# Ternary-weight preparation split between Pool and Vector, and the tail reordered around the last feed-forward chunk with output matmuls issued by input half

A Trainium2 kernel in raw Bass, reviewed for correctness before it was run.

## The reference

~~~python
import numpy as np
import jax
import jax.numpy as jnp
def _softmax(x, axis=-1):
    return jax.nn.softmax(x, axis=axis)
def _gelu(x):
    return jax.nn.gelu(x, approximate=True)
def _silu(x):
    return jax.nn.silu(x)
def _sigmoid(x):
    return jax.nn.sigmoid(x)
def _layernorm(x, axis=-1, eps=1e-05):
    m = jnp.mean(x, axis=axis, keepdims=True)
    v = jnp.var(x, axis=axis, keepdims=True)
    return (x - m) / jnp.sqrt(v + eps)
def _scatter_add(tgt, idx, src, axis=0):
    return tgt.at[idx].add(src)
def _segment_sum(src, seg, n):
    return jax.ops.segment_sum(src, seg, n)
kernel_name = 'mk_prb_d1_jaxref_r4_a7c8ca'
def setup_inputs(seed: int=0):
    np.random.seed(seed)
    _w = jnp.asarray
    def _L0_attn_setup():
        import jax, jax.numpy as jnp
        import numpy as np
        B, T, D_IN, D_PROJ, D_OUT, MEM = (8, 512, 256, 256, 256, 40)
        def _fsmn_memory(p, memory_weights):
            M = memory_weights.shape[0] - 1
            b, t, d = p.shape
            rhs = memory_weights[1:][::-1].T[:, None, :]
            lhs = jnp.pad(p.transpose(0, 2, 1), ((0, 0), (0, 0), (M - 1, 0)))
            band = jax.lax.conv_general_dilated(lhs, rhs, window_strides=(1,), padding='VALID', feature_group_count=d, dimension_numbers=('NCH', 'OIH', 'NCH')).transpose(0, 2, 1)
            cs = jnp.cumsum(p, axis=1)
            band_sum = cs - jnp.pad(cs, ((0, 0), (M, 0), (0, 0)))[:, :t]
            total = cs[:, -1:]
            return band + memory_weights[0] * (total - band_sum)
        key = jax.random.key(seed)
        k1, k2, k3, k4 = jax.random.split(key, 4)
        x = jax.random.normal(k1, (B, T, D_IN), dtype=jnp.float32)
        lim1 = np.sqrt(6.0 / (D_IN + D_PROJ))
        lim2 = np.sqrt(6.0 / (D_PROJ + D_OUT))
        limm = np.sqrt(6.0 / (MEM + 1 + D_PROJ))
        W1 = jax.random.uniform(k2, (D_IN, D_PROJ), minval=-lim1, maxval=lim1, dtype=jnp.float32)
        W2 = jax.random.uniform(k3, (D_PROJ, D_OUT), minval=-lim2, maxval=lim2, dtype=jnp.float32)
        mw = jax.random.uniform(k4, (MEM + 1, D_PROJ), minval=-limm, maxval=limm, dtype=jnp.float32)
        mw = mw.at[0].set(0.0)
        bias1 = jnp.ones((D_PROJ,), dtype=jnp.float32)
        bias2 = jnp.ones((D_OUT,), dtype=jnp.float32)
        return {'input_data': x, 'W1': W1, 'bias1': bias1, 'W2': W2, 'bias2': bias2, 'memory_weights': mw}
    _L0_attn_in = _L0_attn_setup()
    def _L0_ffn_setup():
        import jax, jax.numpy as jnp
        import numpy as np
        THRESH_FACTOR = 0.7
        def ternary_quantize(w):
            delta = THRESH_FACTOR * jnp.mean(jnp.abs(w))
            return jnp.where(w > delta, 1.0, jnp.where(w < -delta, -1.0, 0.0)).astype(w.dtype)
        key = jax.random.key(seed)
        k1, k2, k3 = jax.random.split(key, 3)
        B, S, D_IN, D_OUT = (8, 1024, 256, 256)
        inp = {'input': jax.random.normal(k1, (B, S, D_IN), dtype=jnp.float32), 'weight': jax.random.normal(k2, (D_OUT, D_IN), dtype=jnp.float32) * (1.0 / np.sqrt(D_IN)), 'alpha': jnp.ones((1,), dtype=jnp.float32), 'bias': jax.random.normal(k3, (D_OUT,), dtype=jnp.float32) * (1.0 / np.sqrt(D_IN))}
        return inp
    _L0_ffn_in = _L0_ffn_setup()
    _d = {'L0_attn_input_data': _L0_attn_in['input_data'], 'L0_attn_W1': _L0_attn_in['W1'], 'L0_attn_bias1': _L0_attn_in['bias1'], 'L0_attn_W2': _L0_attn_in['W2'], 'L0_attn_bias2': _L0_attn_in['bias2'], 'L0_attn_memory_weights': _L0_attn_in['memory_weights'], 'L0_ffn_weight': _L0_ffn_in['weight'], 'L0_ffn_alpha': _L0_ffn_in['alpha'], 'L0_ffn_bias': _L0_ffn_in['bias']}
    _x0 = _d['L0_attn_input_data']
    _d['L0_attn_input_data'] = jax.random.normal(jax.random.fold_in(jax.random.key(seed), 1), (2, 2048, 256), dtype=_x0.dtype)
    del _x0
    return _d
def reference(L0_attn_input_data, L0_attn_W1, L0_attn_bias1, L0_attn_W2, L0_attn_bias2, L0_attn_memory_weights, L0_ffn_weight, L0_ffn_alpha, L0_ffn_bias):
    def _L0_attn_ref(input_data, W1, bias1, W2, bias2, memory_weights):
        import jax, jax.numpy as jnp
        import numpy as np
        B, T, D_IN, D_PROJ, D_OUT, MEM = (8, 512, 256, 256, 256, 40)
        def _fsmn_memory(p, memory_weights):
            M = memory_weights.shape[0] - 1
            b, t, d = p.shape
            rhs = memory_weights[1:][::-1].T[:, None, :]
            lhs = jnp.pad(p.transpose(0, 2, 1), ((0, 0), (0, 0), (M - 1, 0)))
            band = jax.lax.conv_general_dilated(lhs, rhs, window_strides=(1,), padding='VALID', feature_group_count=d, dimension_numbers=('NCH', 'OIH', 'NCH')).transpose(0, 2, 1)
            cs = jnp.cumsum(p, axis=1)
            band_sum = cs - jnp.pad(cs, ((0, 0), (M, 0), (0, 0)))[:, :t]
            total = cs[:, -1:]
            return band + memory_weights[0] * (total - band_sum)
        p = jnp.matmul(input_data, W1) + bias1
        p = _fsmn_memory(p, memory_weights)
        return jnp.matmul(p, W2) + bias2
    def _L0_ffn_ref(input, weight, alpha, bias):
        import jax, jax.numpy as jnp
        import numpy as np
        THRESH_FACTOR = 0.7
        def ternary_quantize(w):
            delta = THRESH_FACTOR * jnp.mean(jnp.abs(w))
            return jnp.where(w > delta, 1.0, jnp.where(w < -delta, -1.0, 0.0)).astype(w.dtype)
        w_ternary = ternary_quantize(weight)
        w_eff = w_ternary * alpha
        out = jnp.einsum('bsd,od->bso', input, w_eff) + bias
        return out
    x = L0_attn_input_data
    xn = _layernorm(x, axis=-1)
    x = x + _L0_attn_ref(xn, L0_attn_W1, L0_attn_bias1, L0_attn_W2, L0_attn_bias2, L0_attn_memory_weights) + _L0_ffn_ref(xn, L0_ffn_weight, L0_ffn_alpha, L0_ffn_bias)
    return x
_drawn_inputs = setup_inputs
def setup_inputs(seed=0):
    import zlib
    import numpy as np
    out = dict(_drawn_inputs(seed))
    spreads = {'L0_attn_bias1': (1.0, 0.6), 'L0_attn_bias2': (1.0, 0.6)}
    factors = {'L0_ffn_bias': 8.0}
    for name, (base, spread) in spreads.items():
        noise = np.random.default_rng([zlib.crc32(name.encode()), seed]).standard_normal(out[name].shape)
        drawn = base * np.exp(spread * noise) if base else spread * noise
        out[name] = jnp.asarray(drawn.astype(out[name].dtype))
    for name, factor in factors.items():
        out[name] = (out[name] * factor).astype(out[name].dtype)
    return out
~~~

## The kernel before

This version passed the check below.

~~~python
import concourse.bass as bass
from concourse import mybir
from contextlib import ExitStack
def fsmn_ternary_layer(nc, x_in, W1_in, b1_in, W2_in, b2_in, mw_in, w_in, alpha_in, bias_in,
                       ident_in, tapsum_in, out):
    f32 = mybir.dt.float32
    f32r = mybir.dt.float32r
    ALU = mybir.AluOpType
    ACT = mybir.ActivationFunctionType
    AX = mybir.AxisListType
    B, S, D = x_in.shape
    TAPS = mw_in.shape[0] - 1
    P = 128
    KH = D // P
    TILES = B * S // P
    CH = 4
    N = CH * P
    CHUNKS = TILES // CH
    CPB = CHUNKS // B
    L = 32
    Q = P // L
    NB = S // L
    LAGS = (TAPS + L - 2) // L + 1
    LEAD = LAGS - 1
    G = KH * L
    GS = 4
    SLOTS = 4
    USES = G // GS // SLOTS
    RUN = LAGS * L
    WROW = P
    assert L - 1 + RUN <= WROW
    C_TAPS, C_TAIL, C_SUM, C_MW0, C_B1, C_ALL = 0, TAPS, 2 * TAPS, 2 * TAPS + 1, 2 * TAPS + 2, 2 * TAPS + 3
    EPS = 1e-5
    WARM = 16
    FIRST = 3
    THRESH = 0.7 / (D * D)
    x_dram = x_in.rearrange("b (t p) c -> p (b t) c", p=P)
    out_dram = out.rearrange("b (t p) c -> p (b t) c", p=P)
    taps_dram = nc.dram_tensor("padded_taps", [Q, G, WROW], f32, kind="Internal")
    ctx = ExitStack()
    with ctx:
        def sb(name, shape, dt=f32):
            return ctx.enter_context(nc.sbuf_tensor(name, shape, dt))
        def sem(name):
            return ctx.enter_context(nc.semaphore(name))
        x = sb("x", [P, TILES, D])
        p = sb("p", [P, G, B, LEAD + NB])
        runs = sb("runs", [P, G, RUN])
        T = [sb(f"T{s}", [P, GS, LAGS, Q, L]) for s in range(SLOTS)]
        y = sb("y", [P, G, B * NB])
        yT0 = p[:, 0:L, :, :].rearrange("p g b n -> p (g b n)")[:, 0:B * S]
        yT1 = [sb(f"yT1_{j}", [P, N]) for j in range(2)]
        xn = [sb(f"xn{j}", [P, CH, D]) for j in range(2)]
        hi = [[sb(f"hi{j}{h}", [P, N], f32r) for h in range(KH)] for j in range(2)]
        lo = [[sb(f"lo{j}{h}", [P, N], f32r) for h in range(KH)] for j in range(2)]
        ffn = [sb(f"ffn{u}", [P, 2 * D]) for u in range(2)]
        stats = [sb(f"stats{j}", [P, CH, 6]) for j in range(2)]
        meanvar = [sb(f"meanvar{j}", [P, CH, 2]) for j in range(2)]
        var = [sb(f"var{j}", [P, CH]) for j in range(2)]
        std = [sb(f"std{j}", [P, CH]) for j in range(2)]
        rinv = [sb(f"rinv{j}", [P, CH]) for j in range(2)]
        newt = [sb(f"newt{j}", [P, CH]) for j in range(2)]
        newt2 = [sb(f"newt2{j}", [P, CH]) for j in range(2)]
        rstd = [sb(f"rstd{j}", [P, CH]) for j in range(2)]
        shift = [sb(f"shift{j}", [P, CH]) for j in range(2)]
        ident = sb("ident", [P, P])
        ones = sb("ones", [P, P])
        tapsum = sb("tapsum", [TAPS + 2, C_ALL])
        mw = sb("mw", [TAPS + 2, D])
        W1 = sb("W1", [P, KH, D])
        W2 = sb("W2", [P, KH, D])
        W1h, W1l = sb("W1h", [P, KH, D], f32r), sb("W1l", [P, KH, D], f32r)
        W2h, W2l = sb("W2h", [P, KH, D], f32r), sb("W2l", [P, KH, D], f32r)
        w, tern = (ffn[u][:, :].rearrange("p (h d) -> p h d", h=KH) for u in range(2))
        wneg = yT1[0][:, :].rearrange("p (h d) -> p h d", h=KH)
        wabs = sb("wabs", [P, 1])
        warm = sb("warm", [P, 1])
        wT = sb("wT", [P, KH, D], f32r)
        delta = sb("delta", [P, 2])
        alpha = sb("alpha", [P, 1])
        biases = sb("biases", [P, 2, D])
        taps = sb("taps", [P, KH, C_ALL])
        wpad = sb("wpad", [P, KH, WROW])
        xsums = sb("xsums", [P, KH, CHUNKS])
        xsum = sb("xsum", [P, KH, B])
        total = sb("total", [P, KH, B])
        b1sum = sb("b1sum", [P, KH])
        const = sb("const", [P, KH, B])
        constT = sb("constT", [P, KH, B, P])
        tail = sb("tail", [P, KH, TAPS])
        biasrow = sb("biasrow", [P, D])
        rows = sb("rows", [P, B, D])
        edge = sb("edge", [TAPS, D])
        def bank(name):
            return ctx.enter_context(nc.psum_tensor(name, [P, N], f32))
        xT_ps = [bank(f"xT_ps{h}") for h in range(KH)]
        pT_ps = [bank(f"pT_ps{h}") for h in range(KH)]
        o_ps = [bank(f"o_ps{u}") for u in range(2)]
        y_ps = [bank(f"y_ps{u}") for u in range(2)]
        out_ps = [xT_ps, o_ps]
        last_ps = y_ps[0][:, 0:D]
        x_loaded = [sem(f"x_loaded{k}") for k in range(CHUNKS)]
        x0_loaded = [sem(f"x0_loaded{u}") for u in range(2)]
        W1_loaded, ident_loaded, mw_loaded = sem("W1_loaded"), sem("ident_loaded"), sem("mw_loaded")
        w_loaded, W2_loaded, small_loaded = sem("w_loaded"), sem("W2_loaded"), sem("small_loaded")
        zeroed = sem("zeroed")
        taps_mm, taps_done, wpad_done, taps_stored = sem("taps_mm"), sem("taps_done"), sem("wpad_done"), sem("taps_stored")
        wabs_done, wsum_mm, delta_done, ndelta_done = sem("wabs_done"), sem("wsum_mm"), sem("delta_done"), sem("ndelta_done")
        wneg_done, tern_done, wT_mm, wT_done = sem("wneg_done"), sem("tern_done"), sem("wT_mm"), sem("wT_done")
        W1h_done, W1l_done, W2h_done, W2l_done = sem("W1h_done"), sem("W1l_done"), sem("W2h_done"), sem("W2l_done")
        runs_loaded = sem("runs_loaded")
        T_built = [sem(f"T_built{s}") for s in range(SLOTS)]
        stats_done, agg_done, var_done, std_done = sem("stats_done"), sem("agg_done"), sem("var_done"), sem("std_done")
        rinv_done, newt_done, newt2_done, rstd_done = sem("rinv_done"), sem("newt_done"), sem("newt2_done"), sem("rstd_done")
        shift_done, xn_done = sem("shift_done"), sem("xn_done")
        xn_first = [sem(f"xn_first{e}") for e in range(2)]
        xT_mm = [sem(f"xT_mm{h}") for h in range(KH)]
        hi_done = [sem(f"hi_done{h}") for h in range(KH)]
        lo_done = [sem(f"lo_done{h}") for h in range(KH)]
        pT_mm = [sem(f"pT_mm{h}") for h in range(KH)]
        p_done = [sem(f"p_done{h}") for h in range(KH)]
        o_mm = [sem(f"o_mm{u}") for u in range(2)]
        o_taken = [sem(f"o_taken{u}") for u in range(2)]
        ffn_added = [sem(f"ffn_added{u}") for u in range(2)]
        xsum_done, total_mm, const_a, const_done = sem("xsum_done"), sem("total_mm"), sem("const_a"), sem("const_done")
        constT_done, tail_done, rows_mm, edge_mm = sem("constT_done"), sem("tail_done"), sem("rows_mm"), sem("edge_mm")
        biasrow_done, rows_done, edge_done, rows_added, edge_added = (
            sem("biasrow_done"), sem("rows_done"), sem("edge_done"), sem("rows_added"), sem("edge_added"))
        y_mm = [sem(f"y_mm{u}") for u in range(2)]
        y_done = [sem(f"y_done{u}") for u in range(2)]
        yT0_done, yT1_done = sem("yT0_done"), sem("yT1_done")
        yhi_done = [sem(f"yhi_done{h}") for h in range(KH)]
        ylo_done = [sem(f"ylo_done{h}") for h in range(KH)]
        out_done = [sem(f"out_done{u}") for u in range(2)]
        out_stored = sem("out_stored")
        ds = bass.ds
        chunk_tiles = lambda k, first=0, count=CH: ds(k * CH + first, count)
        turn = lambda k: k + 2
        block = ctx.enter_context(nc.Block())
        def build_T(engine, s, q, use):
            rows_q = slice(q * L, (q + 1) * L)
            engine.tensor_copy(T[s][rows_q, :, :, q, :],
                               runs[rows_q, ds(use * (SLOTS * GS) + s * GS, GS), :].rearrange("p g (l j) -> p g l j", j=L)
                               ).then_inc(T_built[s], 1)
        @block.sync
        def _(sp):
            def load_x(k):
                sp.dma_start(x[:, k * CH:(k + 1) * CH, :], x_dram[:, k * CH:(k + 1) * CH, :]).then_inc(x_loaded[k], 16)
            for u in range(2):
                sp.dma_start(x[:, 2 * u:2 * u + 2, :], x_dram[:, 2 * u:2 * u + 2, :]).then_inc(x0_loaded[u], 16)
            sp.dma_start(W1[:, :, :], W1_in.rearrange("(h p) c -> p h c", p=P)).then_inc(W1_loaded, 16)
            sp.dma_start(ident[:, :], ident_in).then_inc(ident_loaded, 16)
            load_x(1)
            sp.dma_start(w, w_in.rearrange("(h p) d -> p h d", p=P)).then_inc(w_loaded, 16)
            sp.dma_start(mw[0:TAPS + 1, :], mw_in).then_inc(mw_loaded, 16)
            sp.dma_start(mw[TAPS + 1:TAPS + 2, :], b1_in.rearrange("(a c) -> a c", a=1)).then_inc(mw_loaded, 16)
            sp.dma_start(tapsum[:, :], tapsum_in).then_inc(mw_loaded, 16)
            load_x(2)
            sp.dma_start(alpha[:, :], alpha_in.partition_broadcast(P)).then_inc(small_loaded, 16)
            sp.dma_start(biases[:, 0, :], b2_in.partition_broadcast(P)).then_inc(small_loaded, 16)
            sp.dma_start(biases[:, 1, :], bias_in.partition_broadcast(P)).then_inc(small_loaded, 16)
            for k in range(3, CHUNKS // 2):
                load_x(k)
            sp.wait_ge(wpad_done, 1)
            for q in range(Q):
                sp.dma_start(taps_dram[q, :, :].rearrange("(h r) x -> r h x", h=KH),
                             wpad[q * L:(q + 1) * L, :, :]).then_inc(taps_stored, 16)
            for k in range(CHUNKS // 2, CHUNKS):
                load_x(k)
            sp.wait_ge(taps_stored, 16 * Q)
            for q in range(Q):
                sp.dma_start(runs[q * L:(q + 1) * L, :, :],
                             bass.AP(tensor=taps_dram, offset=q * G * WROW, ap=[[1, L], [WROW, G], [1, RUN]])
                             ).then_inc(runs_loaded, 16)
            sp.dma_start(W2[:, :, :], W2_in.rearrange("(h p) c -> p h c", p=P)).then_inc(W2_loaded, 16)
            def store(k, u):
                sp.wait_ge(out_done[u], k + 1)
                sp.dma_start(out_dram[:, chunk_tiles(k, 2 * u, 2), :], x[:, chunk_tiles(k, 2 * u, 2), :]
                             ).then_inc(out_stored, 16)
            with sp.Fori(0, CHUNKS - 1) as k:
                for u in range(2):
                    store(k, u)
            store(CHUNKS - 1, 0)
            for t in range(2):
                sp.wait_ge(out_done[1], CHUNKS + t)
                sp.dma_start(out_dram[:, TILES - 2 + t, :], x[:, TILES - 2 + t, :]).then_inc(out_stored, 16)
            sp.wait_ge(out_stored, 16 * (2 * CHUNKS + 1))
        @block.gpsimd
        def _(pool):
            nc.gpsimd.memset(ones[:, :], 1.0).then_inc(zeroed, 1)
            nc.gpsimd.memset(wpad[:, :, :], 0.0).then_inc(zeroed, 1)
            nc.gpsimd.memset(p[:, :, :, 0:LEAD], 0.0).then_inc(zeroed, 1)
            for s in range(SLOTS):
                if s == SLOTS - 1:
                    pool.wait_ge(W1h_done, 1)
                    nc.gpsimd.tensor_tensor(W1l[:, :, :], W1[:, :, :], W1h[:, :, :].bitcast(f32),
                                            ALU.subtract).then_inc(W1l_done, 1)
                nc.gpsimd.memset(T[s][:, :, :, :, :], 0.0).then_inc(zeroed, 1)
            pool.wait_ge(zeroed, 2)
            pool.wait_ge(taps_done, 1)
            nc.gpsimd.tensor_copy(wpad[:, :, L - 1:L - 1 + TAPS], taps[:, :, 0:TAPS]).then_inc(wpad_done, 1)
            pool.wait_ge(delta_done, 2)
            nc.gpsimd.tensor_scalar(wneg, w, delta[:, 1:2], None, ALU.is_lt).then_inc(wneg_done, 1)
            nc.gpsimd.tensor_scalar(tern, w, delta[:, 0:1], None, ALU.is_gt).then_inc(wneg_done, 1)
            pool.wait_ge(wneg_done, 2)
            nc.gpsimd.tensor_tensor(tern, tern, wneg, ALU.subtract).then_inc(tern_done, 1)
            pool.wait_ge(small_loaded, 16 * 3)
            nc.gpsimd.tensor_tensor(biasrow[:, :], biases[:, 0, :], biases[:, 1, :], ALU.add).then_inc(biasrow_done, 1)
            def add_ffn(k):
                for u in range(2):
                    pool.wait_ge(o_taken[u], k + 1)
                    at = x[:, chunk_tiles(k, 2 * u, 2), :]
                    nc.gpsimd.tensor_tensor(at, at, ffn[u][:, :].rearrange("p (t c) -> p t c", t=2),
                                            ALU.add).then_inc(ffn_added[u], 1)
            with pool.Fori(0, CHUNKS - 1) as k:
                add_ffn(k)
            pool.wait_ge(rows_done, 1)
            for b in range(B):
                with pool.Fori(0, 2 * CPB) as k:
                    at = x[:, ds(k * 2 + b * (2 * 2 * CPB), 2), :]
                    pool.wait_ge(ffn_added[1], CHUNKS - 1)
                    nc.gpsimd.tensor_tensor(at, at, rows[:, b:b + 1, :].to_broadcast([P, 2, D]),
                                            ALU.add).then_inc(rows_added, 1)
            pool.wait_ge(edge_done, 1)
            pool.wait_ge(rows_added, 2 * CHUNKS)
            for b in range(B):
                at = x[0:TAPS, b * CPB * CH, :]
                if b:
                    pool.wait_ge(edge_added, b)
                nc.gpsimd.tensor_tensor(at, at, edge[:, :], ALU.add).then_inc(edge_added, 1)
            pool.wait_ge(edge_added, B)
            def y_low(k, j):
                pool.wait_ge(yhi_done[0], k + 1)
                nc.gpsimd.tensor_tensor(lo[j][0][:, :], yT0[:, ds(k * N, N)], hi[j][0][:, :].bitcast(f32),
                                        ALU.subtract).then_inc(ylo_done[0], 1)
            for j in range(2):
                y_low(j, j)
            add_ffn(CHUNKS - 1)
            with pool.Fori(1, CHUNKS // 2) as i:
                for j in range(2):
                    y_low(2 * i + j, j)
        @block.scalar
        def _(act):
            def root(n, j, tiles=slice(0, CH)):
                act.wait_ge(var_done, n)
                nc.scalar.activation(std[j][:, tiles], var[j][:, tiles], ACT.Sqrt).then_inc(std_done, 1)
            def normalise_tile(k, j, t):
                return nc.scalar.activation(xn[j][:, t, :], x[:, k * CH + t, :], ACT.Identity,
                                            bias=shift[j][:, t:t + 1], scale=rstd[j][:, t:t + 1])
            def normalise(k, j, reused):
                act.wait_ge(shift_done, turn(k))
                if reused:
                    act.wait_ge(xT_mm[KH - 1], k - 1)
                for t in range(CH):
                    last = normalise_tile(k, j, t)
                last.then_inc(xn_done, 1)
            def x_high(k, j, reused):
                for h in range(KH):
                    act.wait_ge(xT_mm[h], k + 1)
                    if reused and h == 0:
                        act.wait_ge(o_mm[1], k - 1)
                    nc.scalar.activation(hi[j][h][:, :], xT_ps[h][:, :], ACT.Copy,
                                         accum_out=xsums[:, h, ds(k, 1)]).then_inc(hi_done[h], 1)
            def take_ffn(k):
                for u in range(2):
                    act.wait_ge(o_mm[u], k + 1)
                    act.wait_ge(ffn_added[u], k)
                    nc.scalar.activation(ffn[u][:, :], o_ps[u][:, :], ACT.Copy,
                                         scale=alpha[:, 0:1]).then_inc(o_taken[u], 1)
            act.wait_ge(zeroed, 1)
            nc.scalar.activation(warm[:, :], ones[:, 0:1], ACT.Sqrt)
            root(1, 0, slice(0, 2))
            act.wait_ge(W1_loaded, 16)
            nc.scalar.activation(W1h[:, :, :], W1[:, :, :], ACT.Copy).then_inc(W1h_done, 1)
            root(2, 0, slice(2, CH))
            def normalise_first(k, j):
                act.wait_ge(shift_done, turn(k) if k else 1)
                if k >= 2:
                    act.wait_ge(xT_mm[KH - 1], k - 1)
                for t in range(2):
                    normalise_tile(k, j, t).then_inc(xn_first[0], 1)
            normalise_first(0, 0)
            act.wait_ge(w_loaded, 16)
            nc.scalar.activation(wneg, w, ACT.Abs, accum_out=wabs[:, 0:1]).then_inc(wabs_done, 1)
            x_high(0, 0, False)
            root(turn(1), 1)
            normalise_first(1, 1)
            x_high(1, 1, False)
            act.wait_ge(wT_mm, 1)
            nc.scalar.activation(wT[:, :, :], y_ps[1][:, :].rearrange("p (h o) -> p h o", h=KH),
                                 ACT.Copy).then_inc(wT_done, 1)
            root(turn(2), 0)
            normalise_first(2, 0)
            act.wait_ge(small_loaded, 16 * 3)
            take_ffn(0)
            def first_phase(k, j, more=2):
                if more >= 2:
                    root(turn(k + 2), j)
                if more >= 1:
                    x_high(k + 1, 1 - j, True)
                if more >= 2:
                    normalise(k + 2, j, True)
                take_ffn(k)
            first_phase(1, 1)
            with act.Fori(1, CHUNKS // 2 - 1) as i:
                for j in range(2):
                    first_phase(2 * i + j, j)
            first_phase(CHUNKS - 2, 0, more=1)
            act.wait_ge(W2_loaded, 16)
            nc.scalar.activation(W2h[:, :, :], W2[:, :, :], ACT.Copy).then_inc(W2h_done, 1)
            def take_y(i, s):
                act.wait_ge(y_mm[s % 2], i * (SLOTS // 2) + s // 2 + 1)
                nc.scalar.activation(y[:, ds(i * (SLOTS * GS) + s * GS, GS), :],
                                     y_ps[s % 2][:, :].rearrange("p (g n) -> p g n", g=GS),
                                     ACT.Copy).then_inc(y_done[s % 2], 1)
            def y_high_first(k, j):
                act.wait_ge(o_mm[1], k + CHUNKS - 1)
                act.wait_ge(yT0_done, k + 1)
                nc.scalar.activation(hi[j][0][:, :], yT0[:, ds(k * N, N)], ACT.Copy).then_inc(yhi_done[0], 1)
            def y_high_second(k, j):
                act.wait_ge(yT1_done, k + 1)
                nc.scalar.activation(hi[j][1][:, :], yT1[j][:, :], ACT.Copy).then_inc(yhi_done[1], 1)
            with act.Fori(0, USES - 1) as i:
                for s in range(SLOTS):
                    take_y(i, s)
            for s in range(SLOTS):
                if s == 2:
                    y_high_first(0, 0)
                take_y(USES - 1, s)
            y_high_second(0, 0)
            take_ffn(CHUNKS - 1)
            y_high_first(1, 1)
            y_high_second(1, 1)
            with act.Fori(1, CHUNKS // 2) as i:
                for j in range(2):
                    y_high_first(2 * i + j, j)
                    y_high_second(2 * i + j, j)
        @block.vector
        def _(dve):
            V = nc.vector
            def tile_statistics(k, j, tiles):
                for t in tiles:
                    V.bn_stats(stats[j][:, t, :], x[:, k * CH + t, :]).then_inc(stats_done, 1)
            def aggregate(k, j, tiles):
                dve.wait_ge(stats_done, k * CH + tiles[-1] + 1)
                for t in tiles:
                    last = V.bn_aggr(meanvar[j][:, t, :], stats[j][:, t, :])
                last.then_inc(agg_done, 1)
            def variance(n, j, tiles=slice(0, CH)):
                dve.wait_ge(agg_done, n)
                V.tensor_scalar(var[j][:, tiles], meanvar[j][:, tiles, 1], EPS, None, ALU.add).then_inc(var_done, 1)
            def statistics(k, j):
                dve.wait_ge(x_loaded[k], 16)
                tile_statistics(k, j, range(CH))
                aggregate(k, j, range(CH))
                variance(turn(k), j)
            def invert(n, j, tiles=slice(0, CH)):
                dve.wait_ge(std_done, n)
                V.reciprocal(rinv[j][:, tiles], std[j][:, tiles]).then_inc(rinv_done, 1)
            def newton_a(n, j, tiles=slice(0, CH)):
                dve.wait_ge(rinv_done, n)
                V.scalar_tensor_tensor(newt[j][:, tiles], rinv[j][:, tiles], -0.5, rinv[j][:, tiles],
                                       ALU.mult, ALU.mult).then_inc(newt_done, 1)
            def newton_b(n, j, tiles=slice(0, CH)):
                dve.wait_ge(newt_done, n)
                V.tensor_tensor(newt2[j][:, tiles], newt[j][:, tiles], var[j][:, tiles], ALU.mult).then_inc(newt2_done, 1)
            def newton_c(n, j, tiles=slice(0, CH)):
                dve.wait_ge(newt2_done, n)
                V.scalar_tensor_tensor(rstd[j][:, tiles], newt2[j][:, tiles], 1.5, rinv[j][:, tiles],
                                       ALU.add, ALU.mult).then_inc(rstd_done, 1)
            def shifts(n, j, tiles=slice(0, CH)):
                dve.wait_ge(rstd_done, n)
                V.scalar_tensor_tensor(shift[j][:, tiles], meanvar[j][:, tiles, 0], -1.0, rstd[j][:, tiles],
                                       ALU.mult, ALU.mult).then_inc(shift_done, 1)
            def x_low(k, j, h):
                dve.wait_ge(hi_done[h], k + 1)
                V.tensor_tensor(lo[j][h][:, :], xT_ps[h][:, :], hi[j][h][:, :].bitcast(f32),
                                ALU.subtract).then_inc(lo_done[h], 1)
            def to_filter_layout(k, h):
                dve.wait_ge(pT_mm[h], k + 1)
                dst = p[:, h * L:(h + 1) * L, ds(k // CPB, 1), ds((k % CPB) * (N // L) + LEAD, N // L)]
                V.transpose(dst.rearrange("p r b n -> p (b n) r"),
                            pT_ps[h][:, :].rearrange("p (n i) -> p n i", i=L)[:, :, ::-1]).then_inc(p_done[h], 1)
            def normalise_rest(k, j):
                dve.wait_ge(shift_done, turn(k))
                if k >= 2:
                    dve.wait_ge(xT_mm[KH - 1], k - 1)
                for t in range(2, CH):
                    V.tensor_scalar(xn[j][:, t, :], x[:, k * CH + t, :], rstd[j][:, t:t + 1], shift[j][:, t:t + 1],
                                    ALU.mult, ALU.add).then_inc(xn_first[1], 1)
            a, b = slice(0, 2), slice(2, CH)
            dve.wait_ge(x0_loaded[0], 16)
            tile_statistics(0, 0, range(2))
            aggregate(0, 0, range(2))
            variance(1, 0, a)
            dve.wait_ge(x0_loaded[1], 16)
            tile_statistics(0, 0, range(2, CH))
            invert(1, 0, a)
            aggregate(0, 0, range(2, CH))
            newton_a(1, 0, a)
            variance(2, 0, b)
            newton_b(1, 0, a)
            newton_c(1, 0, a)
            shifts(1, 0, a)
            invert(2, 0, b)
            newton_a(2, 0, b)
            newton_b(2, 0, b)
            newton_c(2, 0, b)
            shifts(2, 0, b)
            normalise_rest(0, 0)
            def invert_fully(k, j):
                invert(turn(k), j)
                newton_a(turn(k), j)
                newton_b(turn(k), j)
                newton_c(turn(k), j)
                shifts(turn(k), j)
            statistics(1, 1)
            x_low(0, 0, 0)
            x_low(0, 0, 1)
            invert_fully(1, 1)
            normalise_rest(1, 1)
            dve.wait_ge(wsum_mm, 1)
            V.tensor_scalar(delta[:, 0:1], y_ps[1][:, 0:1], THRESH, None, ALU.mult).then_inc(delta_done, 1)
            V.tensor_scalar(delta[:, 1:2], y_ps[1][:, 0:1], -THRESH, None, ALU.mult).then_inc(delta_done, 1)
            dve.wait_ge(taps_mm, 1)
            V.tensor_copy(taps[:, :, :], y_ps[0][:, 0:KH * C_ALL].rearrange("p (h c) -> p h c", h=KH)).then_inc(taps_done, 1)
            to_filter_layout(0, 0)
            dve.wait_ge(x_loaded[2], 16)
            tile_statistics(2, 0, range(2))
            to_filter_layout(0, 1)
            x_low(1, 1, 0)
            x_low(1, 1, 1)
            tile_statistics(2, 0, range(2, CH))
            aggregate(2, 0, range(CH))
            variance(turn(2), 0)
            invert_fully(2, 0)
            normalise_rest(2, 0)
            def first_phase(k, j, more=2):
                if more >= 2:
                    statistics(k + 2, j)
                to_filter_layout(k, 0)
                if more >= 2:
                    invert(turn(k + 2), j)
                to_filter_layout(k, 1)
                if more >= 2:
                    newton_a(turn(k + 2), j)
                    newton_b(turn(k + 2), j)
                    newton_c(turn(k + 2), j)
                    shifts(turn(k + 2), j)
                if more >= 1:
                    x_low(k + 1, 1 - j, 0)
                    x_low(k + 1, 1 - j, 1)
            for k in range(1, CHUNKS - 2):
                first_phase(k, k % 2)
            dve.wait_ge(runs_loaded, 16 * Q)
            dve.wait_ge(zeroed, 3 + SLOTS)
            def build_slot(s, i):
                for q in range(Q):
                    build_T(V, s, q, i)
            build_slot(0, 0)
            first_phase(CHUNKS - 2, 0, more=1)
            build_slot(1, 0)
            V.tensor_reduce(xsum[:, :, :], xsums[:, :, :].rearrange("p h (b k) -> p h b k", b=B),
                            axis=AX.X, op=ALU.add).then_inc(xsum_done, 1)
            first_phase(CHUNKS - 1, 1, more=0)
            V.tensor_tensor(b1sum[:, :], taps[:, :, C_B1], taps[:, :, C_SUM], ALU.mult).then_inc(const_a, 1)
            for h in range(KH):
                last = V.tensor_scalar(tail[:, h, :], taps[:, h, C_TAIL:C_TAIL + TAPS], taps[:, h, C_B1:C_B1 + 1], None, ALU.mult)
            last.then_inc(tail_done, 1)
            dve.wait_ge(total_mm, 1)
            for h in range(KH):
                V.scalar_tensor_tensor(total[:, h, :], taps[:, h, C_B1:C_B1 + 1].to_broadcast([P, B]), float(S),
                                       xT_ps[0][:, B * h:B * h + B], ALU.mult, ALU.add).then_inc(const_a, 1)
            dve.wait_ge(const_a, 1 + KH)
            for h in range(KH):
                V.tensor_scalar(const[:, h, :], total[:, h, :], taps[:, h, C_MW0:C_MW0 + 1], b1sum[:, h:h + 1],
                                ALU.mult, ALU.add).then_inc(const_done, 1)
            dve.wait_ge(const_done, KH)
            V.tensor_copy(constT[:, :, :, :], const[:, :, :].unsqueeze(3).to_broadcast([P, KH, B, P])).then_inc(constT_done, 1)
            dve.wait_ge(rows_mm, 1)
            dve.wait_ge(biasrow_done, 1)
            for b in range(B):
                last = V.tensor_tensor(rows[:, b, :], xT_ps[1][:, b * D:(b + 1) * D], biasrow[:, :], ALU.add)
            last.then_inc(rows_done, 1)
            dve.wait_ge(edge_mm, 1)
            V.tensor_copy(edge[:, :], pT_ps[0][0:TAPS, 0:D]).then_inc(edge_done, 1)
            def from_filter_layout(dst, k, h):
                src = y[:, h * L:(h + 1) * L, ds(k * (N // L), N // L)].rearrange("p r n -> p n r")
                return V.transpose(dst.rearrange("p (n i) -> p n i", i=L), src)
            for s in range(2, SLOTS):
                build_slot(s, 0)
            def rebuild_slot(i, s):
                dve.wait_ge(y_mm[s % 2], (i - 1) * (SLOTS // 2) + s // 2 + 1)
                build_slot(s, i)
            assert USES // KH + 1 == USES - 1
            with dve.Fori(1, USES - 1) as i:
                for s in range(SLOTS):
                    rebuild_slot(i, s)
            dve.wait_ge(W2h_done, 1)
            V.tensor_tensor(W2l[:, :, :], W2[:, :, :], W2h[:, :, :].bitcast(f32), ALU.subtract).then_inc(W2l_done, 1)
            for u in range(2):
                dve.wait_ge(y_done[u], G // GS // KH // 2)
            for s in range(SLOTS):
                rebuild_slot(USES - 1, s)
                for k in range(s * CHUNKS // SLOTS, (s + 1) * CHUNKS // SLOTS):
                    from_filter_layout(yT0[:, ds(k * N, N)], k, 0).then_inc(yT0_done, 1)
            for u in range(2):
                dve.wait_ge(y_done[u], G // GS // 2)
            def y_transposed(k, j):
                if k >= 2:
                    dve.wait_ge(ylo_done[1], k - 1)
                from_filter_layout(yT1[j][:, :], k, 1).then_inc(yT1_done, 1)
            def y_low(k, j):
                dve.wait_ge(yhi_done[1], k + 1)
                V.tensor_tensor(lo[j][1][:, :], yT1[j][:, :], hi[j][1][:, :].bitcast(f32),
                                ALU.subtract).then_inc(ylo_done[1], 1)
            def finish(k, u):
                dve.wait_ge(o_mm[u], k + CHUNKS + 1)
                at = x[:, chunk_tiles(k, 2 * u, 2), :]
                V.tensor_tensor(at, out_ps[k % 2][u][:, :].rearrange("p (t c) -> p t c", t=2), at,
                                ALU.add).then_inc(out_done[u], 1)
            for k in range(2):
                y_transposed(k, k)
                y_low(k, k)
            y_transposed(2, 0)
            dve.wait_ge(rows_added, 2 * CHUNKS)
            dve.wait_ge(edge_added, B)
            for k in range(CHUNKS - 1):
                finish(k, 0)
                if k + 3 < CHUNKS:
                    y_transposed(k + 3, (k + 3) % 2)
                finish(k, 1)
                if k + 2 < CHUNKS:
                    y_low(k + 2, k % 2)
            for u in range(2):
                dve.wait_ge(ffn_added[u], CHUNKS)
            finish(CHUNKS - 1, 0)
            for t in range(2):
                dve.wait_ge(o_mm[1], 2 * CHUNKS + t)
                at = x[:, TILES - 2 + t, :]
                V.tensor_tensor(at, last_ps[:, :] if t else out_ps[(CHUNKS - 1) % 2][1][:, 0:D], at,
                                ALU.add).then_inc(out_done[1], 1)
        @block.tensor
        def _(pe):
            mm = nc.tensor.matmul
            def transposes(k, j):
                pe.wait_ge(xn_done, k - FIRST + 1)
                for h in range(KH):
                    pe.wait_ge(lo_done[h], k)
                    for t in range(CH):
                        last = nc.tensor.transpose(xT_ps[h][:, t * P:(t + 1) * P], xn[j][:, t, h * P:(h + 1) * P], ident[:, :])
                    last.then_inc(xT_mm[h], 1)
            def project(k, j, halves=range(KH)):
                for h in halves:
                    pe.wait_ge(p_done[h], k)
                    hs = slice(h * P, (h + 1) * P)
                    for d in range(KH):
                        if h == 0:
                            pe.wait_ge(hi_done[d], k + 1)
                        mm(pT_ps[h][:, :], W1h[:, d, hs], hi[j][d][:, :], start=(d == 0), stop=False)
                        mm(pT_ps[h][:, :], W1l[:, d, hs], hi[j][d][:, :], start=False, stop=False)
                    for d in range(KH):
                        if h == 0:
                            pe.wait_ge(lo_done[d], k + 1)
                        last = mm(pT_ps[h][:, :], W1h[:, d, hs], lo[j][d][:, :], start=False, stop=(d == KH - 1))
                    last.then_inc(pT_mm[h], 1)
            def feed_forward(k, j, pairs=range(2)):
                for u in pairs:
                    pe.wait_ge(o_taken[u], k)
                    for t in range(2):
                        cols = slice((2 * u + t) * P, (2 * u + t + 1) * P)
                        for d in range(KH):
                            mm(o_ps[u][:, t * D:(t + 1) * D], hi[j][d][:, cols], wT[:, d, :], start=(d == 0), stop=False)
                            last = mm(o_ps[u][:, t * D:(t + 1) * D], lo[j][d][:, cols], wT[:, d, :],
                                      start=False, stop=(d == KH - 1))
                    last.then_inc(o_mm[u], 1)
            pe.wait_ge(zeroed, 1)
            for _ in range(WARM):
                mm(y_ps[1][:, 0:P], ones[:, :], ones[:, :], start=True, stop=True)
            pe.wait_ge(ident_loaded, 16)
            def first_transposes(k, j):
                for t in (0, 2, 1, 3):
                    pe.wait_ge(xn_first[t // 2], 2 * k + t % 2 + 1)
                    for h in range(KH):
                        if t == 0 and k > 0:
                            pe.wait_ge(lo_done[h], k)
                        last = nc.tensor.transpose(xT_ps[h][:, t * P:(t + 1) * P], xn[j][:, t, h * P:(h + 1) * P], ident[:, :])
                        if t == CH - 1:
                            last.then_inc(xT_mm[h], 1)
            first_transposes(0, 0)
            pe.wait_ge(wabs_done, 1)
            mm(y_ps[1][:, 0:1], ones[:, :], wabs[:, :], start=True, stop=True).then_inc(wsum_mm, 1)
            pe.wait_ge(mw_loaded, 16 * 3)
            for h in range(KH):
                last = mm(y_ps[0][:, h * C_ALL:(h + 1) * C_ALL], mw[:, h * P:(h + 1) * P], tapsum[:, :], start=True, stop=True)
            last.then_inc(taps_mm, 1)
            pe.wait_ge(W1l_done, 1)
            pe.wait_ge(W1h_done, 1)
            def first_phase(k, j):
                project(k, j)
                transposes(k + 1, 1 - j)
                feed_forward(k, j)
            project(0, 0)
            first_transposes(1, 1)
            project(1, 1, [0])
            pe.wait_ge(tern_done, 1)
            for d in range(KH):
                for o in range(KH):
                    last = nc.tensor.transpose(y_ps[1][:, d * D + o * P:d * D + (o + 1) * P], tern[:, o, d * P:(d + 1) * P], ident[:, :])
            last.then_inc(wT_mm, 1)
            project(1, 1, [1])
            pe.wait_ge(wT_done, 1)
            feed_forward(0, 0)
            first_transposes(2, 0)
            feed_forward(1, 1)
            with pe.Fori(1, CHUNKS // 2 - 1) as i:
                for j in range(2):
                    first_phase(2 * i + j, j)
            project(CHUNKS - 2, 0)
            transposes(CHUNKS - 1, 1)
            feed_forward(CHUNKS - 2, 0, [0])
            project(CHUNKS - 1, 1)
            feed_forward(CHUNKS - 2, 0, [1])
            pe.wait_ge(xsum_done, 1)
            for h in range(KH):
                for d in range(KH):
                    last = mm(xT_ps[0][:, B * h:B * h + B], W1[:, d, h * P:(h + 1) * P], xsum[:, d, :],
                              start=(d == 0), stop=(d == KH - 1))
            last.then_inc(total_mm, 1)
            def filter_slot(i, s):
                pe.wait_ge(T_built[s], Q * (i + 1))
                pe.wait_ge(y_done[s % 2], i * (SLOTS // 2) + s // 2)
                for g in range(GS):
                    for lag in range(LAGS):
                        moving = p[:, ds(i * (SLOTS * GS) + s * GS + g, 1), :, LEAD - lag:LEAD - lag + NB]
                        last = mm(y_ps[s % 2][:, g * B * NB:(g + 1) * B * NB], T[s][:, g, lag, :, :].rearrange("p q j -> p (q j)"),
                                  moving.rearrange("p g b n -> p (g b) n"), start=(lag == 0), stop=(lag == LAGS - 1))
                last.then_inc(y_mm[s % 2], 1)
            pe.wait_ge(taps_done, 1)
            for h in range(KH):
                pe.wait_ge(p_done[h], CHUNKS)
            pe.wait_ge(zeroed, 3 + SLOTS)
            filter_slot(0, 0)
            pe.wait_ge(W2_loaded, 16)
            pe.wait_ge(constT_done, 1)
            pe.wait_ge(tail_done, 1)
            for b in range(B):
                for h in range(KH):
                    last = mm(xT_ps[1][:, b * D:(b + 1) * D], constT[:, h, b, :], W2[:, h, :], start=(h == 0), stop=(h == KH - 1))
            last.then_inc(rows_mm, 1)
            for h in range(KH):
                last = mm(pT_ps[0][0:TAPS, 0:D], tail[:, h, :], W2[:, h, :], start=(h == 0), stop=(h == KH - 1))
            last.then_inc(edge_mm, 1)
            for s in range(1, SLOTS):
                filter_slot(0, s)
            with pe.Fori(1, USES) as i:
                for s in range(SLOTS):
                    filter_slot(i, s)
            feed_forward(CHUNKS - 1, 1)
            pe.wait_ge(W2l_done, 1)
            pe.wait_ge(rows_done, 1)
            def output(k, j, reused=True, final=False):
                for h in range(KH):
                    pe.wait_ge(yhi_done[h], k + 1)
                    pe.wait_ge(ylo_done[h], k + 1)
                    for u in range(2):
                        if h == 0 and reused:
                            pe.wait_ge(out_done[u], k - 1)
                        for t in range(2):
                            cols = slice((2 * u + t) * P, (2 * u + t + 1) * P)
                            alone = final and u == 1 and t == 1
                            dst = last_ps[:, :] if alone else out_ps[j][u][:, t * D:(t + 1) * D]
                            mm(dst, hi[j][h][:, cols], W2h[:, h, :], start=(h == 0 and (t == 0 or alone)), stop=False,
                               skip_group_check=True)
                            mm(dst, hi[j][h][:, cols], W2l[:, h, :], start=False, stop=False, skip_group_check=True)
                            last = mm(dst, lo[j][h][:, cols], W2h[:, h, :], start=False, stop=(h == KH - 1),
                                      skip_group_check=True)
                            if final and h == KH - 1 and u == 1 and t == 0:
                                last.then_inc(o_mm[u], 1)
                        if h == KH - 1:
                            last.then_inc(o_mm[u], 1)
            output(0, 0, reused=False)
            for u in range(2):
                pe.wait_ge(o_taken[u], CHUNKS)
            output(1, 1, reused=False)
            with pe.Fori(1, CHUNKS // 2 - 1) as i:
                for j in range(2):
                    output(2 * i + j, j)
            output(CHUNKS - 2, 0)
            output(CHUNKS - 1, 1, final=True)
_INS = ["L0_attn_input_data", "L0_attn_W1", "L0_attn_bias1", "L0_attn_W2", "L0_attn_bias2",
        "L0_attn_memory_weights", "L0_ffn_weight", "L0_ffn_alpha", "L0_ffn_bias"]
def _constants(taps):
    import numpy as np
    m = np.zeros((taps + 2, 2 * taps + 3), np.float32)
    for d in range(taps):
        m[1 + d, d] = 1
        m[0, d] = -1
        m[1 + d, taps:taps + d] = -1
        m[0, taps + d] = taps - 1 - d
    m[1:taps + 1, 2 * taps] = 1
    m[0, 2 * taps] = -taps
    m[0, 2 * taps + 1] = 1
    m[taps + 1, 2 * taps + 2] = 1
    return {"ident": np.eye(128, dtype=np.float32), "tapsum": m}
def kernel(**inputs):
    import numpy as np
    import concourse.bacc as bacc
    from concourse.bass_utils import run_bass_kernel_spmd
    nc = bacc.Bacc("TRN2", target_bir_lowering=False, num_devices=1)
    arrays, args = {}, []
    consts = _constants(inputs["L0_attn_memory_weights"].shape[0] - 1)
    for name, a in [(n, inputs[n]) for n in _INS] + list(consts.items()):
        a = np.ascontiguousarray(a)
        arrays[f"in_{name}_dram"] = a
        args.append(nc.dram_tensor(f"in_{name}_dram", a.shape, mybir.dt.from_np(a.dtype), kind="ExternalInput").ap())
    shape = inputs["L0_attn_input_data"].shape
    args.append(nc.dram_tensor("out_dram", shape, mybir.dt.float32, kind="ExternalOutput").ap())
    fsmn_ternary_layer(nc, *args)
    r = run_bass_kernel_spmd(nc, [arrays], core_ids=[0])
    return r.results[0]["out_dram"]
~~~

## The change

The change shortens two waits on the critical path. At the start, the threshold `delta` is computed earlier. Pool makes only the negative mask, Vector forms the ternary weights in one fused instruction, and the weight transposes no longer split `project(1, 1)`. At the end, the last feed-forward chunk moves ahead of the last use of the filter slots. The output matmuls are issued by input half, with a new semaphore `first_half_used`, so the first halves of chunks 0 and 1 run before their second halves are ready.

~~~diff
--- before.py
+++ after.py
@@ -127,8 +127,9 @@
         biasrow_done, rows_done, edge_done, rows_added, edge_added = (
             sem("biasrow_done"), sem("rows_done"), sem("edge_done"), sem("rows_added"), sem("edge_added"))
         y_mm = [sem(f"y_mm{u}") for u in range(2)]
         y_done = [sem(f"y_done{u}") for u in range(2)]
+        first_half_used = sem("first_half_used")
         yT0_done, yT1_done = sem("yT0_done"), sem("yT1_done")
         yhi_done = [sem(f"yhi_done{h}") for h in range(KH)]
         ylo_done = [sem(f"ylo_done{h}") for h in range(KH)]
         out_done = [sem(f"out_done{u}") for u in range(2)]
@@ -195,16 +196,13 @@
                     pool.wait_ge(W1h_done, 1)
                     nc.gpsimd.tensor_tensor(W1l[:, :, :], W1[:, :, :], W1h[:, :, :].bitcast(f32),
                                             ALU.subtract).then_inc(W1l_done, 1)
                 nc.gpsimd.memset(T[s][:, :, :, :, :], 0.0).then_inc(zeroed, 1)
+            pool.wait_ge(delta_done, 2)
+            nc.gpsimd.tensor_scalar(wneg, w, delta[:, 1:2], None, ALU.is_lt).then_inc(wneg_done, 1)
             pool.wait_ge(zeroed, 2)
             pool.wait_ge(taps_done, 1)
             nc.gpsimd.tensor_copy(wpad[:, :, L - 1:L - 1 + TAPS], taps[:, :, 0:TAPS]).then_inc(wpad_done, 1)
-            pool.wait_ge(delta_done, 2)
-            nc.gpsimd.tensor_scalar(wneg, w, delta[:, 1:2], None, ALU.is_lt).then_inc(wneg_done, 1)
-            nc.gpsimd.tensor_scalar(tern, w, delta[:, 0:1], None, ALU.is_gt).then_inc(wneg_done, 1)
-            pool.wait_ge(wneg_done, 2)
-            nc.gpsimd.tensor_tensor(tern, tern, wneg, ALU.subtract).then_inc(tern_done, 1)
             pool.wait_ge(small_loaded, 16 * 3)
             nc.gpsimd.tensor_tensor(biasrow[:, :], biases[:, 0, :], biases[:, 1, :], ALU.add).then_inc(biasrow_done, 1)
             def add_ffn(k):
                 for u in range(2):
@@ -227,17 +225,14 @@
                 at = x[0:TAPS, b * CPB * CH, :]
                 if b:
                     pool.wait_ge(edge_added, b)
                 nc.gpsimd.tensor_tensor(at, at, edge[:, :], ALU.add).then_inc(edge_added, 1)
-            pool.wait_ge(edge_added, B)
+            add_ffn(CHUNKS - 1)
             def y_low(k, j):
                 pool.wait_ge(yhi_done[0], k + 1)
                 nc.gpsimd.tensor_tensor(lo[j][0][:, :], yT0[:, ds(k * N, N)], hi[j][0][:, :].bitcast(f32),
                                         ALU.subtract).then_inc(ylo_done[0], 1)
-            for j in range(2):
-                y_low(j, j)
-            add_ffn(CHUNKS - 1)
-            with pool.Fori(1, CHUNKS // 2) as i:
+            with pool.Fori(0, CHUNKS // 2) as i:
                 for j in range(2):
                     y_low(2 * i + j, j)
         @block.scalar
         def _(act):
@@ -313,29 +308,32 @@
                 nc.scalar.activation(y[:, ds(i * (SLOTS * GS) + s * GS, GS), :],
                                      y_ps[s % 2][:, :].rearrange("p (g n) -> p g n", g=GS),
                                      ACT.Copy).then_inc(y_done[s % 2], 1)
             def y_high_first(k, j):
-                act.wait_ge(o_mm[1], k + CHUNKS - 1)
                 act.wait_ge(yT0_done, k + 1)
                 nc.scalar.activation(hi[j][0][:, :], yT0[:, ds(k * N, N)], ACT.Copy).then_inc(yhi_done[0], 1)
             def y_high_second(k, j):
                 act.wait_ge(yT1_done, k + 1)
                 nc.scalar.activation(hi[j][1][:, :], yT1[j][:, :], ACT.Copy).then_inc(yhi_done[1], 1)
             with act.Fori(0, USES - 1) as i:
                 for s in range(SLOTS):
                     take_y(i, s)
+            take_ffn(CHUNKS - 1)
             for s in range(SLOTS):
                 if s == 2:
-                    y_high_first(0, 0)
+                    for j in range(2):
+                        act.wait_ge(o_mm[1], j + CHUNKS - 1)
+                        y_high_first(j, j)
                 take_y(USES - 1, s)
-            y_high_second(0, 0)
-            take_ffn(CHUNKS - 1)
-            y_high_first(1, 1)
-            y_high_second(1, 1)
+            for j in range(2):
+                y_high_second(j, j)
             with act.Fori(1, CHUNKS // 2) as i:
                 for j in range(2):
-                    y_high_first(2 * i + j, j)
-                    y_high_second(2 * i + j, j)
+                    k = 2 * i + j
+                    act.wait_ge(first_half_used, k - 1)
+                    y_high_first(k, j)
+                    act.wait_ge(o_mm[1], k + CHUNKS - 1)
+                    y_high_second(k, j)
         @block.vector
         def _(dve):
             V = nc.vector
             def tile_statistics(k, j, tiles):
@@ -414,17 +412,19 @@
                 newton_b(turn(k), j)
                 newton_c(turn(k), j)
                 shifts(turn(k), j)
             statistics(1, 1)
+            dve.wait_ge(wsum_mm, 1)
+            V.tensor_scalar(delta[:, 0:1], y_ps[1][:, 0:1], THRESH, None, ALU.mult).then_inc(delta_done, 1)
+            V.tensor_scalar(delta[:, 1:2], y_ps[1][:, 0:1], -THRESH, None, ALU.mult).then_inc(delta_done, 1)
             x_low(0, 0, 0)
             x_low(0, 0, 1)
             invert_fully(1, 1)
             normalise_rest(1, 1)
-            dve.wait_ge(wsum_mm, 1)
-            V.tensor_scalar(delta[:, 0:1], y_ps[1][:, 0:1], THRESH, None, ALU.mult).then_inc(delta_done, 1)
-            V.tensor_scalar(delta[:, 1:2], y_ps[1][:, 0:1], -THRESH, None, ALU.mult).then_inc(delta_done, 1)
             dve.wait_ge(taps_mm, 1)
             V.tensor_copy(taps[:, :, :], y_ps[0][:, 0:KH * C_ALL].rearrange("p (h c) -> p h c", h=KH)).then_inc(taps_done, 1)
+            dve.wait_ge(wneg_done, 1)
+            V.scalar_tensor_tensor(tern, w, delta[:, 0:1], wneg, ALU.is_gt, ALU.subtract).then_inc(tern_done, 1)
             to_filter_layout(0, 0)
             dve.wait_ge(x_loaded[2], 16)
             tile_statistics(2, 0, range(2))
             to_filter_layout(0, 1)
@@ -601,15 +601,14 @@
                 transposes(k + 1, 1 - j)
                 feed_forward(k, j)
             project(0, 0)
             first_transposes(1, 1)
-            project(1, 1, [0])
             pe.wait_ge(tern_done, 1)
             for d in range(KH):
                 for o in range(KH):
                     last = nc.tensor.transpose(y_ps[1][:, d * D + o * P:d * D + (o + 1) * P], tern[:, o, d * P:(d + 1) * P], ident[:, :])
             last.then_inc(wT_mm, 1)
-            project(1, 1, [1])
+            project(1, 1)
             pe.wait_ge(wT_done, 1)
             feed_forward(0, 0)
             first_transposes(2, 0)
             feed_forward(1, 1)
@@ -652,43 +651,50 @@
                 last = mm(pT_ps[0][0:TAPS, 0:D], tail[:, h, :], W2[:, h, :], start=(h == 0), stop=(h == KH - 1))
             last.then_inc(edge_mm, 1)
             for s in range(1, SLOTS):
                 filter_slot(0, s)
-            with pe.Fori(1, USES) as i:
+            with pe.Fori(1, USES - 1) as i:
                 for s in range(SLOTS):
                     filter_slot(i, s)
             feed_forward(CHUNKS - 1, 1)
+            for s in range(SLOTS):
+                filter_slot(USES - 1, s)
             pe.wait_ge(W2l_done, 1)
             pe.wait_ge(rows_done, 1)
-            def output(k, j, reused=True, final=False):
-                for h in range(KH):
-                    pe.wait_ge(yhi_done[h], k + 1)
-                    pe.wait_ge(ylo_done[h], k + 1)
-                    for u in range(2):
-                        if h == 0 and reused:
-                            pe.wait_ge(out_done[u], k - 1)
-                        for t in range(2):
-                            cols = slice((2 * u + t) * P, (2 * u + t + 1) * P)
-                            alone = final and u == 1 and t == 1
-                            dst = last_ps[:, :] if alone else out_ps[j][u][:, t * D:(t + 1) * D]
-                            mm(dst, hi[j][h][:, cols], W2h[:, h, :], start=(h == 0 and (t == 0 or alone)), stop=False,
-                               skip_group_check=True)
-                            mm(dst, hi[j][h][:, cols], W2l[:, h, :], start=False, stop=False, skip_group_check=True)
-                            last = mm(dst, lo[j][h][:, cols], W2h[:, h, :], start=False, stop=(h == KH - 1),
-                                      skip_group_check=True)
-                            if final and h == KH - 1 and u == 1 and t == 0:
-                                last.then_inc(o_mm[u], 1)
-                        if h == KH - 1:
+            def output_half(k, j, h, reused=True, final=False):
+                pe.wait_ge(yhi_done[h], k + 1)
+                pe.wait_ge(ylo_done[h], k + 1)
+                for u in range(2):
+                    if h == 0 and reused:
+                        pe.wait_ge(out_done[u], k - 1)
+                    for t in range(2):
+                        cols = slice((2 * u + t) * P, (2 * u + t + 1) * P)
+                        alone = final and u == 1 and t == 1
+                        dst = last_ps[:, :] if alone else out_ps[j][u][:, t * D:(t + 1) * D]
+                        mm(dst, hi[j][h][:, cols], W2h[:, h, :], start=(h == 0 and (t == 0 or alone)), stop=False,
+                           skip_group_check=True)
+                        mm(dst, hi[j][h][:, cols], W2l[:, h, :], start=False, stop=False, skip_group_check=True)
+                        last = mm(dst, lo[j][h][:, cols], W2h[:, h, :], start=False, stop=(h == KH - 1),
+                                  skip_group_check=True)
+                        if final and h == KH - 1 and u == 1 and t == 0:
                             last.then_inc(o_mm[u], 1)
-            output(0, 0, reused=False)
+                    if h == KH - 1:
+                        last.then_inc(o_mm[u], 1)
+                if h == 0:
+                    last.then_inc(first_half_used, 1)
+            output_half(0, 0, 0, reused=False)
             for u in range(2):
                 pe.wait_ge(o_taken[u], CHUNKS)
-            output(1, 1, reused=False)
+            output_half(1, 1, 0, reused=False)
+            for j in range(2):
+                output_half(j, j, 1)
             with pe.Fori(1, CHUNKS // 2 - 1) as i:
                 for j in range(2):
-                    output(2 * i + j, j)
-            output(CHUNKS - 2, 0)
-            output(CHUNKS - 1, 1, final=True)
+                    for h in range(KH):
+                        output_half(2 * i + j, j, h)
+            for j in range(2):
+                for h in range(KH):
+                    output_half(CHUNKS - 2 + j, j, h, final=(j == 1))
 _INS = ["L0_attn_input_data", "L0_attn_W1", "L0_attn_bias1", "L0_attn_W2", "L0_attn_bias2",
         "L0_attn_memory_weights", "L0_ffn_weight", "L0_ffn_alpha", "L0_ffn_bias"]
 def _constants(taps):
     import numpy as np
~~~

## The check

The check is the build for the chip, then a run in the instruction-level simulator with its race detector on. The run must end, and the outputs must be finite and agree with the reference within bounds. The ways it can end:

A. it passes
B. a data race: two accesses to the same memory (SBUF, PSUM or DRAM) that nothing orders, a PSUM bank conflict among them
C. a semaphore race: a wait that different increments can meet, or an increment or clear that is not ordered with a wait and can change what the wait sees
D. deadlock or hang: instructions wait on each other for ever, whether the build finds the cycle, the simulator stops, or the run times out
E. NaN or inf turns up in an output or on the way
F. wrong values: finite, but they differ from the reference by more than the check allows
G. a read of memory that was never written or still holds another tile's data, or an access out of bounds
H. the build refuses the kernel: no space, an operand or instruction that the hardware rules do not allow, or a check of the builder such as low-precision accumulation
I. the chip stops the program with an error

## The review, before the run

Constants: CHUNKS=8, USES=4, SLOTS=4, KH=2, G=64, B=2.

**Ternary path.** Vector now reads `w`, `wneg` and `delta[:, 0:1]`.
- It waits `wneg_done` 1. Pool increments that after waiting `delta_done` 2, so Vector's own `delta` write is complete.
- `w` reaches Vector through `w_loaded`, `wabs_done` and `wsum_mm`.
- ACT's Abs write into `wneg` precedes Pool's write by the same chain.
- `(w > delta) - wneg` is exact in fp32 and gives the same three values.
- All operands start at partition 0, and the pointer scalar is in SBUF.
- `tern` and `w` alias `ffn[1]` and `ffn[0]`. `take_ffn(0)` overwrites them only after `o_mm`, which PE raises after `tern_done` and `wT_done`.
- `wneg` aliases `yT1[0]`, which is rewritten only at the end.

**Start-up deadlock.** `delta` needs `wsum_mm`. That needs `first_transposes(0, 0)` and ACT's Abs, and both precede anything that waits on `x_low`.
- PE waits `tern_done` after `first_transposes(1, 1)`. Its inputs `lo_done` 1 and `normalise_rest(1, 1)` come before `tern` in Vector's order.
- `project(1, 1)` needs `p_done` 1 and `lo_done` 2. Vector issues those after `tern` without needing `project(1, 1)`.
- `y_ps[1]` goes sum, `delta` read, transposes, `wT` copy, filter. Each step is behind a wait.

**Last feed-forward.** `feed_forward(7)` waits `o_taken` 7, set by `take_ffn(6)`.
- ACT's `take_ffn(7)` now sits after its three looped uses. It needs `o_mm` 8, which PE gives after use 2.
- `filter_slot(3, s)` needs `y_done` 6 or 7. The loop leaves 6 and `take_y(3, 0)` and `take_y(3, 1)` give 7, so there is no cycle.
- Pool's `add_ffn(7)` touches tiles 28–31. The row adds on them are closed by `rows_added` 16. The edge adds touch tiles 0 and 16, so the dropped Pool wait on `edge_added` protected nothing there. Vector still waits for it before `finish`.

**Reuse of `hi[j][0]` and `lo[j][0]`.** This area deserves the least trust.
- For k=0 and 1, ACT waits `o_mm[1]` 7 and 8, the last feed-forward reads of each buffer.
- For k≥2 it waits `first_half_used` k-1. PE increments it once per h=0 half, in the order 0,1,2,…, so k-1 means half (k-2, 0) is finished.
- That half itself waited `ylo_done[0]`, so Pool's read of the old `hi` is finished too.
- Pool's write of `lo[j][0]` follows `yhi_done[0]` k+1 and inherits this order.

**Reuse of `hi[j][1]`, `lo[j][1]` and `yT1`.** ACT waits `o_mm[1]` k+7, which is 8 feed-forwards plus outputs 0..k-2. For k=0 and 1 its earlier wait for 8 covers both. Vector's `y_low` follows `yhi_done[1]`, and `y_transposed` follows `ylo_done[1]` k-1.

**Output PSUM.** Chunks 0 and 1 are open together but in different banks, `xT_ps` and `o_ps`.
- `start` is set only at h=0, t=0, which clears the bank's written-bits. The t=1 columns then overwrite, and h=1 adds. No other matmul enters the bank in between.
- `output_half(1, 1, 0)` follows `o_taken` 8. The `xT_ps` reuse follows `rows_done`.
- From k=2, h=0 waits `out_done` k-1.
- Final chunk: `o_mm[1]` reaches 15 after output 6, then 16 and 17, matching `2 * CHUNKS + t`. The last tile starts its own group in `y_ps[0]`.

**Tail deadlock.** Half (1,0) needs `ylo_done[0]` 2 and so Pool past `add_ffn(7)`, which depends on feed-forward 7 and on no output. Second half 0 needs `yT1_done` 1, which follows all `take_y`; none of those waits for an output. `y_low(k+2)` follows `finish(k, 1)`, which needs only output k.

**`yT0` over `p`.** It covers groups 0–31, read by uses 0 and 1. Vector waits `y_done` 4 on both banks before writing.

**Numerics.** The accumulation order within each destination is unchanged. Each changed semaphore has one incrementing engine.

Chances: A 91%, B 3%, C 1%, D 2%, E 0.5%, F 1%, G 0.5%, H 1%, I 0%.

Forecast: A.

## The result

The version passed the check.

## Which parts matter

Each of these was run through the same check:

- the change without its part at lines 202 to 231 (from `pool.wait_ge(delta_done, 2)`) of the kernel before: failed with a data race ("RaceCondition: Single-core race (core 0) / WRITE(yT1_0) without proper synchronization with prior op READ(yT1_0) which is DVE instruction #44, but this WRITE is only synchronized with DVE instructions through #43. / Prior Instruction I-659 : DVE TensorScalarPtr wait:S[wneg_done]>=1 out=[dt.float32@ffn1_set:[[512, 128], [1, 512]]] in=[dt.float32@ffn0_set:[[512, 128], [1, 512]], dt.float32@delta_set:[[2, 128], [1, 1]], dt.float32@yT1_0_set:[[512, 128], [1, 512]]] op0=AluOpType.is_gt reverse0=False op1=AluOpType.subtract reverse1=False apply_transpose=False")
- the change without its part at lines 326 to 418 (from `for s in range(SLOTS):`) of the kernel before: deadlocked ("DeadlockException: Deadlock detected! / simulate(): machine quiescent with 28 timeline(s) still parked — deadlock: /   core 0 I-1188: parked on DeviceAcquire { device: Engine { engine: PE, component: WAIT_STAGE }, role: OTHER, parts: DeviceParts { mask: 65535, mode: 0 } }")
- the change without its part at lines 611 to 690 (from `project(1, 1, [1])`) of the kernel before: failed with a data race ("RaceCondition: Single-core race (core 0) / READ(hi10) without proper synchronization with prior op WRITE(hi10) which is Activation instruction #13, but this READ is only synchronized with Activation instructions through #12. / Prior Instruction I-272 : ACT Activation wait:S[xT_mm0]>=2 out=[dt.float32r@hi10_set:[[512, 128], [1, 512]], dt.float32@xsums_set+1:[[16, 128], [1, 1]]] in=[dt.float32@xT_ps0_set:[[512, 128], [1, 512]], 0, 1, 0] func=ActivationFunctionType.Copy  update:S[hi_done0]++1")

## Why

**Ternary weights.** Vector's new instruction reads `delta[:, 0:1]` as a per-partition scalar, `wneg` and `w`.
- `dve.wait_ge(wneg_done, 1)` orders it after Pool's mask. Pool's own `pool.wait_ge(delta_done, 2)` puts Vector's `delta` writes before that.
- One increment is enough because Pool now writes `wneg` once.

The run without lines 202 to 231 shows this. Counting from the hunk headers, that variant keeps the early mask but also leaves the old mask at line 203.
- The first mask satisfies `wneg_done` 1, so Vector may read while Pool writes `wneg` again. `wneg` is `yT1[0]`.
- The report names Vector's read #44 and synchronisation only through #43. #43 fits the `taps` copy just before it, whose `taps_done` Pool waits for.
- The report does not print the writer. The mask at line 203 is a reading of the code.

**Projection of chunk 1.** `project(1, 1)` must run both halves, h=0 first: each half fills its own `pT_ps[h]`, and inside `project` the waits on `hi_done` and `lo_done` stand only under `if h == 0`. The run without lines 611 to 690 keeps the deletion of `project(1, 1, [0])` but restores `project(1, 1, [1])`. The h=0 half and its waits are gone, and PE reads `hi10` without the wait. The reported write, Activation #13, counts out as the first activation of `x_high(1, 1)`. #12 is the last `normalise_first(1, 1)` activation, which PE did wait for.

**Threshold moved earlier.** By its line numbers, the run without lines 326 to 418 drops the early `delta` writes while the deletion of the late ones stays. No instruction then raises `delta_done`.
- In code order, Pool stops at `pool.wait_ge(delta_done, 2)`, before the mask.
- Vector passes `taps` and stops at `dve.wait_ge(wneg_done, 1)`.
- PE stops at `pe.wait_ge(tern_done, 1)`, after `first_transposes(1, 1)`.

PE waits for Vector, Vector for Pool, and Pool for a producer that is absent. The message names only a PE wait stage, so this chain is a reading. In the full version the two writes stand after `statistics(1, 1)`. The one wait put before them is `wsum_mm`, which does not depend on `x_low`.

**Tail, by reading.**
- `first_half_used` rises once per h=0 half, in chunk order. `act.wait_ge(first_half_used, k - 1)` therefore means half (k-2, 0) is done before `hi[j][0]` is rewritten. A wait of k-2 would let ACT overwrite a buffer still being read (not run).
- Chunks 0 and 1 are covered by `o_mm[1]` 7 and 8, and second halves from chunk 2 by `o_mm[1]` k+7.
- `feed_forward(CHUNKS - 1, 1)` needs `o_taken` 7. `take_ffn(CHUNKS - 1)` needs its result and `ffn_added` 7, which Pool's loop gives after `take_ffn(CHUNKS - 2)`. The last filter slots need `y_done` 6, which ACT's loop has already given, and 7, which `take_y(USES - 1, 0)` and `take_y(USES - 1, 1)` give, so these waits form no cycle.
- Chunks 0 and 1 accumulate at the same time in different banks, `xT_ps` and `o_ps`. The Trainium skill's PSUM page says a starting matmul clears the written-bits of its whole bank per quadrant. One shared bank would therefore have lost a partial sum (not run).
- `pe.wait_ge(o_taken[u], CHUNKS)` keeps chunk 1 off `o_ps` until the feed-forward result has been copied out.

**Not settled.** All three partial runs have a sufficient cause in the start-up code. None isolates `first_half_used`, the moved `add_ffn(CHUNKS - 1)` or the interleaved halves. Those rest on the full pass and the counts above.

## On a chip

No chip run is shown, so real timing and precision on silicon stay open. The Trainium skill's VectorE page says a per-partition scalar written by one Vector instruction can be read stale by the next without a semaphore. In the code, `delta` reaches its Vector reader through `delta_done` and `wneg_done`, which covers that case.

## The review in hindsight

The forecast was right. It rested on many steps, and two are worth naming. One was tracing `delta_done` to `wneg_done` to Vector: "Pool increments that after waiting `delta_done` 2". The other was counting `first_half_used`: "k-1 means half (k-2, 0) is finished".

The first is where the run with the old mask left in raced, so the review looked in the right place.

One thin spot is real. It listed what `project(1, 1)` needs, but did not say that inside `project` the `hi_done` and `lo_done` waits exist only under `if h == 0`. The merged call keeps these waits ahead of both halves because it still runs h=0 first. The third partial run fails on exactly that point.

It named the reuse of `hi[j][0]` and `lo[j][0]` as least trusted. No partial run shown tests that area apart from the rest.

## What to carry to other kernels

When work moves from one engine to another, remove the old writer together with moving the wait. A leftover write after the counted increment can race with the reader which that count releases, as the first partial run is read above. When calls are split or merged by half, check which half carries the waits, since running only the other half can leave its reads unordered. When a producer is moved, confirm that exactly one copy remains, and check whether a partial run that fails early says anything about the later code.
